# A change to a kernel

A Trainium2 kernel in Tile for eight cores. Each change is traced through the code before it is run; then its result is given, and at the end why.

## The inputs

From the reference program:

~~~python
kernel_name = 'mk_prb_d1_jaxref_r4_43d43f'
_drawn_inputs = setup_float32
def setup_float32(seed: int=0):
    np.random.seed(seed)
    _w = jnp.asarray
    def _L0_attn_setup():
        import jax, jax.numpy as jnp
        import numpy as np
        DIM = 256
        B, S = (4, 1024)
        key = jax.random.key(0)
        ks = jax.random.split(key, 7)
        s = 1.0 / np.sqrt(DIM)
        return {'x': jax.random.normal(ks[0], (B, S, DIM), dtype=jnp.float32), 'wq': jax.random.uniform(ks[1], (DIM, DIM), minval=-s, maxval=s, dtype=jnp.float32), 'bq': jax.random.uniform(ks[2], (DIM,), minval=-s, maxval=s, dtype=jnp.float32), 'wk': jax.random.uniform(ks[3], (DIM, DIM), minval=-s, maxval=s, dtype=jnp.float32), 'bk': jax.random.uniform(ks[4], (DIM,), minval=-s, maxval=s, dtype=jnp.float32), 'wv': jax.random.uniform(ks[5], (DIM, DIM), minval=-s, maxval=s, dtype=jnp.float32), 'bv': jax.random.uniform(ks[6], (DIM,), minval=-s, maxval=s, dtype=jnp.float32)}
    _L0_attn_in = _L0_attn_setup()
    def _L0_ffn_setup():
        import jax, jax.numpy as jnp
        import numpy as np
        ALPHA = 1.0
        key = jax.random.key(0)
        ks = jax.random.split(key, 7)
        B, S, IN, OUT = (8, 2048, 256, 256)
        RANK, DDIM, UDIM = (4, 100, 50)
        return {'hidden_states': jax.random.normal(ks[0], (B, S, IN), dtype=jnp.float32), 'W': jax.random.normal(ks[1], (OUT, IN), dtype=jnp.float32) * 0.02, 'b': jax.random.normal(ks[2], (OUT,), dtype=jnp.float32) * 0.02, 'lora_down': jax.random.normal(ks[3], (RANK, DDIM), dtype=jnp.float32) * 0.1, 'lora_up': jax.random.normal(ks[4], (UDIM, RANK), dtype=jnp.float32) * 0.1, 'down_aux': jax.random.normal(ks[5], (DDIM, IN), dtype=jnp.float32) * 0.03, 'up_aux': jax.random.normal(ks[6], (OUT, UDIM), dtype=jnp.float32) * 0.03}
    _L0_ffn_in = _L0_ffn_setup()
    _d = {'L0_attn_x': _L0_attn_in['x'], 'L0_attn_wq': _L0_attn_in['wq'], 'L0_attn_bq': _L0_attn_in['bq'], 'L0_attn_wk': _L0_attn_in['wk'], 'L0_attn_bk': _L0_attn_in['bk'], 'L0_attn_wv': _L0_attn_in['wv'], 'L0_attn_bv': _L0_attn_in['bv'], 'L0_ffn_W': _L0_ffn_in['W'], 'L0_ffn_b': _L0_ffn_in['b'], 'L0_ffn_lora_down': _L0_ffn_in['lora_down'], 'L0_ffn_lora_up': _L0_ffn_in['lora_up'], 'L0_ffn_down_aux': _L0_ffn_in['down_aux'], 'L0_ffn_up_aux': _L0_ffn_in['up_aux']}
    _x0 = _d['L0_attn_x']
    _d['L0_attn_x'] = jax.random.normal(jax.random.fold_in(jax.random.key(0), 1), (8, 1024, 256), dtype=_x0.dtype)
    del _x0
    return _d
def setup_float32(seed=0):
    import zlib
    import numpy as np
    out = dict(_drawn_inputs(seed))
    spreads = {}
    factors = {'L0_attn_wq': 4.408,
     'L0_attn_bq': 8.0,
     'L0_attn_wk': 4.331,
     'L0_attn_bk': 64.0,
     'L0_ffn_b': 2.923,
     'L0_ffn_lora_down': 2.965,
     'L0_ffn_lora_up': 3.319,
     'L0_ffn_down_aux': 3.093,
     'L0_ffn_up_aux': 3.071,
     'L0_attn_bv': 3.235}
    for name, (base, spread) in spreads.items():
        noise = np.random.default_rng([zlib.crc32(name.encode()), seed]).standard_normal(out[name].shape)
        drawn = base * np.exp(spread * noise) if base else spread * noise
        out[name] = jnp.asarray(drawn.astype(out[name].dtype))
    for name, factor in factors.items():
        out[name] = (out[name] * factor).astype(out[name].dtype)
    return out
def setup_inputs():
    return {k: jnp.asarray(v).astype(jnp.bfloat16) for k, v in setup_float32(0).items()}
~~~

## The kernel

This version passes the check below.

~~~python
import concourse.bass as bass
import concourse.tile as tile
from concourse import mybir
from concourse.libnrt import PhysicalAddress, get_dma_mask_from_physical, logical_to_physical_core_id
from concourse.kernels.custom_comms.mesh import tile_mesh_allgather_device
from concourse.masks import make_identity
BF = mybir.dt.bfloat16
F32 = mybir.dt.float32
ACT = mybir.ActivationFunctionType
ALU = mybir.AluOpType
AX = mybir.AxisListType
ET = mybir.EngineType
NT = 8
D = 256
CO = D // 8
def input_shard_spec():
    cores = ("core_a", "core_b", "hbm")
    return {
        "L0_attn_x": (cores, None, None),
        "L0_attn_wv": (cores, None),
        "L0_ffn_W": (cores, None),
        "L0_ffn_up_aux": (cores, None),
    }
def _route(arm, src_rank, dst_rank):
    first = arm.logical - arm.logical % 8
    src = logical_to_physical_core_id(first + src_rank, arm.node_id_4, trn_type="TRN2")
    dst = logical_to_physical_core_id(first + dst_rank, arm.node_id_4, trn_type="TRN2")
    pa = PhysicalAddress.from_phys(dst, node_id=arm.node_id_4)
    return pa, get_dma_mask_from_physical(src, dst)
CHUNKS = ((0, 2), (2, 2), (4, 2), (6, 1), (7, 1))
SHIFT = 24.0
FP = 16
INV_LO, INV_HI = 1e-20, 1e25
def kernel(tc, ins, outs):
    nc = tc.nc
    x, out = ins["L0_attn_x"], outs[0]
    with (
        tc.tile_pool(name="const", bufs=1) as cp,
        tc.tile_pool(name="work", bufs=3) as wp,
        tc.tile_pool(name="ps", bufs=8, space=bass.MemoryType.PSUM) as ps,
    ):
        x_sb = cp.tile([128, NT, D], BF, name="x_sb")
        wq = cp.tile([128, 2, D], BF, name="wq")
        wk = cp.tile([128, 2, D], BF, name="wk")
        ww = cp.tile([128, D], BF, name="ww")
        bq = cp.tile([128, 2], BF, name="bq")
        lora = cp.tile([128, 2 * 128 + D + CO], BF, name="lora")
        ldT, lu, da, uaT = lora[:, :128], lora[:, 128:256], lora[:, 256 : 256 + D], lora[:, 256 + D :]
        bvb = cp.tile([128, 2, D], BF, name="bvb")
        bb = cp.tile([128, D], F32, name="bb")
        ident = cp.tile([128, 128], BF, name="ident")
        warm = cp.tile([128, 512], BF, name="warm")
        eps = cp.tile([128, 1], F32, name="eps")
        shift = cp.tile([128, 1], F32, name="shift")
        stats = cp.tile([128, NT, 6], F32, name="stats")
        mv = cp.tile([128, NT, 2], F32, name="mv")
        lnv = cp.tile([128, NT], F32, name="lnv")
        rstd = cp.tile([128, NT], F32, name="rstd")
        xn = cp.tile([128, NT, D], BF, name="xn")
        xnT = cp.tile([128, 2, NT * 128], BF, name="xnT")
        A = cp.tile([128, 2, D], BF, name="A")
        cb = cp.tile([128, 2], F32, name="cb")
        GT = cp.tile([128, 2, NT * 128], BF, name="GT")
        lr = cp.tile([128, D + CO], BF, name="lr")
        myT = cp.tile([128, 2, 2 * CO], BF, name="myT")
        allT = cp.tile([128, 8, 2, 2 * CO], BF, name="allT")
        V = cp.tile([128, NT, D + 8], BF, name="V")
        R = cp.tile([128, NT, D], F32, name="R")
        PT = [cp.tile([128, NT, n * 128], BF, name=f"PT{c}") for c, (_, n) in enumerate(CHUNKS)]
        rl = cp.tile([128, NT], F32, name="rl")
        ge = cp.tile([128, NT], F32, name="ge")
        good = cp.tile([128, NT], BF, name="good")
        ones = cp.tile([128, FP], BF, name="ones")
        count = cp.tile([FP, 1], F32, name="count")
        counts = cp.tile([FP, 8], F32, name="counts")
        total_good = cp.tile([FP, 1], F32, name="total_good")
        bad = cp.tile([FP, 1], mybir.dt.int32, name="bad")
        recv = [cp.tile([128, 7, D], BF, name=f"recv{t}") for t in range(NT - 1)]
        near = cp.tile([128, 3, D], BF, name="near")
        far = cp.tile([128, 4, D], BF, name="far")
        o_sb = [cp.tile([128, D], BF, name=f"o{t}") for t in range(NT)]
        out_v = out.rearrange("r (p t) d -> t p r d", p=128)
        def load(eng, tile, name, pat=None, **kw):
            src = ins[name]
            eng.dma_start(out=tile, in_=src.rearrange(pat, **kw) if pat else src[:, :])
        def stat(t):
            nc.vector.bn_stats(stats[:, t], x_sb[:, t])
        def aggr(t):
            nc.vector.bn_aggr(mv[:, t], stats[:, t])
        def rs(h):
            ts = slice(2 * h, 2 * h + 2)
            nc.scalar.activation(lnv[:, ts], mv[:, ts, 1], ACT.Ln, bias=eps[:])
            yield
            nc.scalar.activation(rstd[:, ts], lnv[:, ts], ACT.Exp, scale=-0.5)
            yield
        def norm(t, eng):
            eng.tensor_scalar(xn[:, t], x_sb[:, t], mv[:, t, 0:1], rstd[:, t : t + 1], ALU.subtract, ALU.mult)
        pts = {}
        def trans(t):
            h, u = divmod(t, 2)
            if u == 0:
                pts[h] = ps.tile([128, 2, 2, 128], BF, name="pt", tag="ps")
            for c in range(2):
                nc.tensor.transpose(pts[h][:, c, u], xn[:, t, c * 128 : (c + 1) * 128], ident[:])
        def evac(h, copy):
            copy(xnT[:, :, h * 256 : (h + 1) * 256], pts[h][:].rearrange("p c t s -> p c (t s)"))
        def make_a():
            pa = ps.tile([128, 512], F32, name="pa", tag="ps")
            for i in range(2):
                for oc in range(2):
                    nc.tensor.matmul(
                        pa[:, i * D : (i + 1) * D], wq[:, oc, i * 128 : (i + 1) * 128], wk[:, oc], start=oc == 0, stop=oc == 1
                    )
            nc.scalar.activation(A[:].rearrange("p c o -> p (c o)"), pa[:], ACT.Copy, scale=1.0 / 16)
        def make_cb():
            pcb = ps.tile([128, 512], F32, name="pcb", tag="ps")
            for j in range(2):
                for oc in range(2):
                    nc.tensor.matmul(
                        pcb[:, j : j + 1], wk[:, oc, j * 128 : (j + 1) * 128], bq[:, oc : oc + 1], start=oc == 0, stop=oc == 1
                    )
            nc.scalar.activation(cb[:], pcb[:, :2], ACT.Copy, scale=1.0 / 16)
        def make_w():
            pl = ps.tile([128, 512], F32, name="pl", tag="ps")
            nc.tensor.matmul(pl[:, :D], ldT, da, start=True, stop=True)
            yield
            nc.tensor.matmul(pl[:, D : D + CO], lu, uaT, start=True, stop=True)
            pw = ps.tile([128, 2, 2 * CO], F32, name="pw", tag="ps")
            for ic in range(2):
                nc.tensor.matmul(pw[:, ic], ww[:, ic * 128 : (ic + 1) * 128], ident[:, : 2 * CO], start=ic == 0, stop=False, skip_group_check=True)
            yield
            nc.scalar.copy(lr[:], pl[:, : D + CO])
            yield
            for ic in range(2):
                nc.tensor.matmul(pw[:, ic, CO:], lr[:, ic * 128 : (ic + 1) * 128], lr[:, D:], start=False, stop=True, skip_group_check=True)
            yield
            nc.vector.tensor_copy(myT[:], pw[:])
            cc.remote_dma_broadcast_einops(
                allT[:].rearrange("p r c o -> p r (c o)"),
                myT[:].rearrange("p c o -> p (c o)"),
                remote_sem=cc.sems[NT + 3],
                repeat="R p f -> S p R f",
            )
            yield
            cc.wait_inc(cc.sems[NT + 3], 16, acquire=[allT[:]])
            yield
        def make_g(c):
            cs = slice(c * 256, (c + 1) * 256)
            pg = [ps.tile([128, 512], F32, name="pg", tag="ps") for _ in range(2 if c == 0 else 1)]
            pj = [pg[0][:, :256], pg[-1][:, 256:]]
            for j in range(2):
                for i in range(2):
                    nc.tensor.matmul(pj[j], A[:, i, j * 128 : (j + 1) * 128], xnT[:, i, cs], start=i == 0, stop=i == 1)
            yield
            nc.scalar.activation(GT[:, 0, cs], pj[0], ACT.Identity, bias=cb[:, 0:1])
            yield
            nc.vector.tensor_scalar(GT[:, 1, cs], pj[1], cb[:, 1:2], None, ALU.add)
            yield
        def scores(c, *units):
            t0, n = CHUNKS[c]
            cs = slice(t0 * 128, (t0 + n) * 128)
            for u in units:
                ks = range(u * 4 // n, (u + 1) * 4 // n)
                s = ps.tile([128, 4 // n, n * 128], F32, name="s", tag="ps")
                for k in ks:
                    for j in range(2):
                        nc.tensor.matmul(s[:, k - ks[0]], xnT[:, j, k * 128 : (k + 1) * 128], GT[:, j, cs], start=j == 0, stop=j == 1)
                nc.scalar.activation(PT[c][:, ks[0] : ks[-1] + 1], s[:], ACT.Exp, bias=shift[:])
        def value(h):
            pv = ps.tile([128, 2, D], F32, name="pv", tag="ps")
            for u in range(2):
                t = 2 * h + u
                for i in range(2):
                    nc.tensor.matmul(pv[:, u], xnT[:, i, t * 128 : (t + 1) * 128], allT[:, :, i, :CO], start=i == 0, stop=i == 1)
            yield
            nc.vector.tensor_add(V[:, 2 * h : 2 * h + 2, :D], pv[:], bb[:].unsqueeze(1).broadcast_to([128, 2, D]))
            yield
        def ffn(t):
            pf = ps.tile([128, 512], F32, name="pf", tag="ps")
            for i in range(2):
                nc.tensor.matmul(pf[:, :D], xnT[:, i, t * 128 : (t + 1) * 128], allT[:, :, i, CO:], start=i == 0, stop=i == 1)
            nc.vector.tensor_add(R[:, t], pf[:, :D], x_sb[:, t])
        with (
            tc.manual_schedule(engines={ET.PE, ET.Activation, ET.DVE, ET.Pool, ET.SP}),
            tc.collective(replica_groups=[list(range(8))], shared_outs=[r[:] for r in (*recv, near, far, counts, allT)], sems=NT + 4) as cc,
        ):
            def attend(t):
                c = max(i for i, (t0, _) in enumerate(CHUNKS) if t0 <= t)
                u = t - CHUNKS[c][0]
                po = ps.tile([128, 512], F32, name="po", tag="ps")
                for k in range(NT):
                    nc.tensor.matmul(
                        po[:, : D + 1], PT[c][:, k, u * 128 : (u + 1) * 128], V[:, k, : D + 1], start=k == 0, stop=k == NT - 1
                    )
                nc.vector.reciprocal(rl[:, t : t + 1], po[:, D : D + 1])
                nc.vector.scalar_tensor_tensor(o_sb[t][:], po[:, :D], rl[:, t : t + 1], R[:, t], ALU.mult, ALU.add)
                for arm in tc.SwitchCoreId([ET.Pool, ET.SP], n=128):
                    rank = arm.logical % 8
                    if rank == 0:
                        if t == 0:
                            cc.wait_entry_barrier(synchronizes=[])
                        nc.sync.dma_start(out=out_v[t, :, 0], in_=o_sb[t][:])
                        groups = ((1, 8, cc.sems[t]),) if t < NT - 1 else ((1, 4, cc.sems[t]), (4, 8, cc.sems[NT + 1]))
                        for lo, hi, sem in groups:
                            total = sum(_route(arm, r, 0)[1].bit_count() for r in range(lo, hi))
                            dst = recv[t][:] if t < NT - 1 else (near if lo == 1 else far)[:]
                            cc.wait_inc(sem, total, acquire=[dst])
                            nc.sync.dma_start(out=out_v[t, :, lo:hi], in_=dst)
                    else:
                        pa, mask = _route(arm, rank, 0)
                        if t < NT - 1:
                            dst, sem = recv[t][:, rank - 1], cc.sems[t]
                        elif rank < 4:
                            dst, sem = near[:, rank - 1], cc.sems[t]
                        else:
                            dst, sem = far[:, rank - 4], cc.sems[NT + 1]
                        cc.remote_dma(
                            dst,
                            o_sb[t][:],
                            remote_sem=sem,
                            pid=pa.pnc,
                            routing_id=pa.rid,
                            dma_engine_mask=mask,
                            local_sem=cc.sems[NT],
                        )
            nc.scalar.preload_act_table_set("natural_log_exp_and_others")
            xr = x.rearrange("b (p t) d -> p (b t) d", p=128)
            def load_x(lo):
                nc.sync.dma_start(out=x_sb[:, lo : lo + 2], in_=xr[:, lo : lo + 2])
            nc.vector.memset(warm[:], 0.0)
            nc.vector.memset(lora[:], 0.0)
            load(nc.gpsimd, uaT[:50], "L0_ffn_up_aux", "o u -> u o")
            load(nc.gpsimd, ldT[:100, :4], "L0_ffn_lora_down", "r d -> d r")
            load(nc.gpsimd, lu[:50, :4], "L0_ffn_lora_up")
            load_x(0), load_x(2)
            load(nc.sync, wq[:], "L0_attn_wq", "(c p) i -> p c i", p=128)
            load(nc.sync, wk[:], "L0_attn_wk", "(c p) i -> p c i", p=128)
            load_x(4)
            load(nc.sync, da[:100], "L0_ffn_down_aux")
            load(nc.sync, bq[:], "L0_attn_bq", "(c p) -> p c", p=128)
            load(nc.sync, ww[:CO], "L0_attn_wv")
            load(nc.sync, ww[CO : 2 * CO], "L0_ffn_W")
            load_x(6)
            nc.sync.dma_start(out=bvb[:, 0], in_=ins["L0_attn_bv"][:].unsqueeze(0).broadcast_to([128, D]))
            nc.sync.dma_start(out=bvb[:, 1], in_=ins["L0_ffn_b"][:].unsqueeze(0).broadcast_to([128, D]))
            make_identity(nc, ident[:])
            nc.gpsimd.memset(ww[64:128], 0.0)
            nc.gpsimd.memset(V[:, :, D : D + 1], 1.0)
            nc.gpsimd.memset(ones[:], 1.0)
            nc.vector.memset(eps[:], 1e-5)
            nc.vector.memset(shift[:], -SHIFT)
            dummy = ps.tile([128, 512], F32, name="dummy", tag="ps")
            for _ in range(8):
                nc.tensor.matmul(dummy[:], warm[:, :128], warm[:], start=True, stop=True)
            r0, r1, r2, r3 = map(rs, range(4))
            g0, g1, g2, g3 = map(make_g, range(4))
            v0, v1, v2, v3 = map(value, range(4))
            we = make_w()
            stat(0), stat(1), aggr(0), aggr(1)
            next(r0), next(r0)
            stat(2), stat(3), aggr(2), aggr(3)
            next(r1), next(r1)
            make_a()
            norm(0, nc.vector), norm(1, nc.vector)
            trans(0), trans(1)
            stat(4)
            make_cb()
            norm(2, nc.vector)
            aggr(4)
            evac(0, nc.vector.tensor_copy)
            norm(3, nc.vector)
            next(we)
            next(g0), next(g0), next(g0)
            trans(2), trans(3)
            evac(1, nc.vector.tensor_copy)
            stat(5), aggr(5)
            next(we)
            next(we)
            next(r2), next(r2)
            stat(6)
            scores(0, 0)
            next(g1)
            next(we)
            next(g1)
            norm(4, nc.vector), norm(5, nc.gpsimd)
            next(we)
            next(g1)
            nc.gpsimd.tensor_add(bb[:], bvb[:, 0], bvb[:, 1])
            scores(0, 1)
            trans(4), trans(5)
            evac(2, nc.vector.tensor_copy)
            stat(7), aggr(6), aggr(7)
            scores(1, 0)
            next(r3), next(r3)
            norm(6, nc.vector), norm(7, nc.gpsimd)
            next(we)
            scores(1, 1)
            trans(6), trans(7)
            evac(3, nc.vector.tensor_copy)
            scores(0, 2)
            next(g2), next(g2), next(g2)
            next(v0), next(v0)
            scores(0, 3)
            next(v1), next(v1)
            scores(1, 2)
            next(v2), next(v2)
            next(v3), next(v3)
            scores(1, 3)
            ffn(0)
            attend(0)
            ffn(1)
            attend(1)
            scores(2, 0)
            ffn(2)
            attend(2)
            scores(2, 1)
            next(g3), next(g3), next(g3)
            ffn(3)
            attend(3)
            scores(2, 2, 3)
            ffn(4)
            attend(4)
            scores(3, 0, 1)
            ffn(5)
            attend(5)
            scores(4, 0)
            ffn(6)
            attend(6)
            scores(4, 1)
            ffn(7)
            attend(7)
            nc.vector.tensor_scalar(ge[:], rl[:], INV_LO, None, ALU.is_ge)
            nc.vector.scalar_tensor_tensor(good[:], rl[:], INV_HI, ge[:], ALU.is_le, ALU.mult)
            pg = ps.tile([128, 512], F32, name="pgood", tag="ps")
            nc.tensor.matmul(pg[:FP, :NT], ones[:], good[:], start=True, stop=True)
            nc.vector.tensor_reduce(count[:], pg[:FP, :NT], AX.X, ALU.add)
            cc.remote_dma_broadcast_einops(
                counts[:].unsqueeze(2), count[:], remote_sem=cc.sems[NT + 2], repeat="R p f -> S p R f"
            )
            cc.wait_inc(cc.sems[NT + 2], 16, acquire=[counts[:]])
            for arm in tc.SwitchCoreId([ET.Pool], n=128):
                rank = arm.logical % 8
                if rank:
                    sent = NT * _route(arm, rank, 0)[1].bit_count()
                    cc.wait_inc(cc.sems[NT], sent, acquire_for_writing=[o[:] for o in o_sb], block_collective=True)
            nc.vector.tensor_reduce(total_good[:], counts[:], AX.X, ALU.add)
            nc.vector.tensor_scalar(bad[:], total_good[:], 8 * NT * 128 - 0.5, None, ALU.is_lt)
        verdict = nc.values_load(bad[0:1, 0:1], min_val=0, max_val=1)
        with tc.If(verdict > 0):
            o_all = cp.tile([128, NT, D], BF, name="o_all")
            every = cp.tile([128, 8, NT * D], BF, name="every")
            for t in range(NT):
                qs = slice(t * 128, (t + 1) * 128)
                ss = [ps.tile([128, 512], F32, name="se", tag="ps") for _ in range(2)]
                mx = wp.tile([128, 2], F32, name="mx")
                nm = wp.tile([128, 1], F32, name="nm")
                for n in range(2):
                    for j in range(2):
                        nc.tensor.matmul(ss[n][:], GT[:, j, qs], xnT[:, j, n * 512 : (n + 1) * 512], start=j == 0, stop=j == 1)
                    nc.vector.tensor_reduce(mx[:, n : n + 1], ss[n][:], AX.X, ALU.max)
                nc.vector.tensor_reduce(nm[:], mx[:], AX.X, ALU.max, negate=True)
                P = wp.tile([128, 1024], BF, name="P")
                l = wp.tile([128, 2], F32, name="l")
                for n in range(2):
                    nc.scalar.activation(P[:, n * 512 : (n + 1) * 512], ss[n][:], ACT.Exp, bias=nm[:], accum_out=l[:, n : n + 1])
                pt = ps.tile([128, 8, 128], BF, name="pte", tag="ps")
                for k in range(NT):
                    nc.tensor.transpose(pt[:, k], P[:, k * 128 : (k + 1) * 128], ident[:])
                PTe = wp.tile([128, 8, 128], BF, name="PTe")
                nc.vector.tensor_copy(PTe[:], pt[:])
                po = ps.tile([128, 512], F32, name="poe", tag="ps")
                for k in range(NT):
                    nc.tensor.matmul(po[:, :D], PTe[:, k], V[:, k, :D], start=k == 0, stop=k == NT - 1)
                ri = wp.tile([128, 1], F32, name="ri")
                nc.vector.tensor_reduce(ri[:], l[:], AX.X, ALU.add)
                nc.vector.reciprocal(ri[:], ri[:])
                nc.vector.scalar_tensor_tensor(o_all[:, t], po[:, :D], ri[:], R[:, t], ALU.mult, ALU.add)
            tile_mesh_allgather_device(
                tc, every[:], o_all[:].rearrange("p t d -> p (t d)"), "R p f -> S p R f", replica_groups=[list(range(8))]
            )
            nc.sync.dma_start(out=out.rearrange("r (p t) d -> p r (t d)", p=128), in_=every[:])
~~~

## The check

Each version is built for the chip and then run in the instruction-level simulator with its race detector on. The run must end, and the outputs must be finite and agree with the reference within bounds. A version can fail by a data race, a semaphore race, a deadlock, NaN or inf, wrong values, a read of memory that it has not written, or a refusal by the build. The simulator fills memory that was never written with NaN and refuses most reads of bytes that still belong to an earlier tile. Tile gives a tile its slot at its first write; tiles of one tag take their slots in the order in which the code first writes them, while other ready work may be reordered; a deadlock over slots is found when the kernel is built.

## Change 1, to the kernel above

~~~diff
--- before.py
+++ after.py
@@ -17,7 +17,6 @@
     cores = ("core_a", "core_b", "hbm")
     return {
         "L0_attn_x": (cores, None, None),
-        "L0_attn_wv": (cores, None),
         "L0_ffn_W": (cores, None),
         "L0_ffn_up_aux": (cores, None),
     }
@@ -42,6 +41,7 @@
         x_sb = cp.tile([128, NT, D], BF, name="x_sb")
         wq = cp.tile([128, 2, D], BF, name="wq")
         wk = cp.tile([128, 2, D], BF, name="wk")
+        wv = cp.tile([128, 2, D], BF, name="wv")
         ww = cp.tile([128, D], BF, name="ww")
         bq = cp.tile([128, 2], BF, name="bq")
         lora = cp.tile([128, 2 * 128 + D + CO], BF, name="lora")
@@ -62,8 +62,9 @@
         cb = cp.tile([128, 2], F32, name="cb")
         GT = cp.tile([128, 2, NT * 128], BF, name="GT")
         lr = cp.tile([128, D + CO], BF, name="lr")
-        myT = cp.tile([128, 2, 2 * CO], BF, name="myT")
-        allT = cp.tile([128, 8, 2, 2 * CO], BF, name="allT")
+        wvT = cp.tile([128, 2, D], BF, name="wvT")
+        myT = cp.tile([128, 2, CO], BF, name="myT")
+        allT = cp.tile([128, 8, 2, CO], BF, name="allT")
         V = cp.tile([128, NT, D + 8], BF, name="V")
         R = cp.tile([128, NT, D], F32, name="R")
         PT = [cp.tile([128, NT, n * 128], BF, name=f"PT{c}") for c, (_, n) in enumerate(CHUNKS)]
@@ -120,19 +121,25 @@
                         pcb[:, j : j + 1], wk[:, oc, j * 128 : (j + 1) * 128], bq[:, oc : oc + 1], start=oc == 0, stop=oc == 1
                     )
             nc.scalar.activation(cb[:], pcb[:, :2], ACT.Copy, scale=1.0 / 16)
+        def make_wvT():
+            pw = ps.tile([128, 2, 2, 128], F32, name="pwv", tag="ps")
+            for ic in range(2):
+                for oc in range(2):
+                    nc.tensor.matmul(pw[:, ic, oc], wv[:, oc, ic * 128 : (ic + 1) * 128], ident[:], start=True, stop=True)
+            nc.scalar.copy(wvT[:].rearrange("p c o -> p (c o)"), pw[:].rearrange("p c o i -> p (c o i)"))
         def make_w():
             pl = ps.tile([128, 512], F32, name="pl", tag="ps")
             nc.tensor.matmul(pl[:, :D], ldT, da, start=True, stop=True)
             yield
             nc.tensor.matmul(pl[:, D : D + CO], lu, uaT, start=True, stop=True)
-            pw = ps.tile([128, 2, 2 * CO], F32, name="pw", tag="ps")
+            pw = ps.tile([128, 2, CO], F32, name="pw", tag="ps")
             for ic in range(2):
-                nc.tensor.matmul(pw[:, ic], ww[:, ic * 128 : (ic + 1) * 128], ident[:, : 2 * CO], start=ic == 0, stop=False, skip_group_check=True)
+                nc.tensor.matmul(pw[:, ic], ww[:, ic * 128 : (ic + 1) * 128], ident[:, :CO], start=ic == 0, stop=False, skip_group_check=True)
             yield
             nc.scalar.copy(lr[:], pl[:, : D + CO])
             yield
             for ic in range(2):
-                nc.tensor.matmul(pw[:, ic, CO:], lr[:, ic * 128 : (ic + 1) * 128], lr[:, D:], start=False, stop=True, skip_group_check=True)
+                nc.tensor.matmul(pw[:, ic], lr[:, ic * 128 : (ic + 1) * 128], lr[:, D:], start=False, stop=True, skip_group_check=True)
             yield
             nc.vector.tensor_copy(myT[:], pw[:])
             cc.remote_dma_broadcast_einops(
@@ -154,7 +161,10 @@
             yield
             nc.scalar.activation(GT[:, 0, cs], pj[0], ACT.Identity, bias=cb[:, 0:1])
             yield
-            nc.vector.tensor_scalar(GT[:, 1, cs], pj[1], cb[:, 1:2], None, ALU.add)
+            if c == 0:
+                nc.scalar.activation(GT[:, 1, cs], pj[1], ACT.Identity, bias=cb[:, 1:2])
+            else:
+                nc.vector.tensor_scalar(GT[:, 1, cs], pj[1], cb[:, 1:2], None, ALU.add)
             yield
         def scores(c, *units):
             t0, n = CHUNKS[c]
@@ -171,14 +181,14 @@
             for u in range(2):
                 t = 2 * h + u
                 for i in range(2):
-                    nc.tensor.matmul(pv[:, u], xnT[:, i, t * 128 : (t + 1) * 128], allT[:, :, i, :CO], start=i == 0, stop=i == 1)
+                    nc.tensor.matmul(pv[:, u], xnT[:, i, t * 128 : (t + 1) * 128], wvT[:, i], start=i == 0, stop=i == 1)
             yield
             nc.vector.tensor_add(V[:, 2 * h : 2 * h + 2, :D], pv[:], bb[:].unsqueeze(1).broadcast_to([128, 2, D]))
             yield
         def ffn(t):
             pf = ps.tile([128, 512], F32, name="pf", tag="ps")
             for i in range(2):
-                nc.tensor.matmul(pf[:, :D], xnT[:, i, t * 128 : (t + 1) * 128], allT[:, :, i, CO:], start=i == 0, stop=i == 1)
+                nc.tensor.matmul(pf[:, :D], xnT[:, i, t * 128 : (t + 1) * 128], allT[:, :, i], start=i == 0, stop=i == 1)
             nc.vector.tensor_add(R[:, t], pf[:, :D], x_sb[:, t])
         with (
             tc.manual_schedule(engines={ET.PE, ET.Activation, ET.DVE, ET.Pool, ET.SP}),
@@ -229,23 +239,22 @@
                 nc.sync.dma_start(out=x_sb[:, lo : lo + 2], in_=xr[:, lo : lo + 2])
             nc.vector.memset(warm[:], 0.0)
             nc.vector.memset(lora[:], 0.0)
+            make_identity(nc, ident[:])
+            nc.gpsimd.memset(ww[CO:128], 0.0)
+            nc.gpsimd.memset(V[:, :, D : D + 1], 1.0)
+            load(nc.gpsimd, lu[:50, :4], "L0_ffn_lora_up")
+            load(nc.gpsimd, ldT[:100, :4], "L0_ffn_lora_down", "r d -> d r")
             load(nc.gpsimd, uaT[:50], "L0_ffn_up_aux", "o u -> u o")
-            load(nc.gpsimd, ldT[:100, :4], "L0_ffn_lora_down", "r d -> d r")
-            load(nc.gpsimd, lu[:50, :4], "L0_ffn_lora_up")
             load_x(0), load_x(2)
             load(nc.sync, wq[:], "L0_attn_wq", "(c p) i -> p c i", p=128)
             load(nc.sync, wk[:], "L0_attn_wk", "(c p) i -> p c i", p=128)
-            load_x(4)
-            load(nc.sync, da[:100], "L0_ffn_down_aux")
+            load_x(4), load_x(6)
+            load(nc.sync, wv[:], "L0_attn_wv", "(c p) i -> p c i", p=128)
             load(nc.sync, bq[:], "L0_attn_bq", "(c p) -> p c", p=128)
-            load(nc.sync, ww[:CO], "L0_attn_wv")
-            load(nc.sync, ww[CO : 2 * CO], "L0_ffn_W")
-            load_x(6)
             nc.sync.dma_start(out=bvb[:, 0], in_=ins["L0_attn_bv"][:].unsqueeze(0).broadcast_to([128, D]))
             nc.sync.dma_start(out=bvb[:, 1], in_=ins["L0_ffn_b"][:].unsqueeze(0).broadcast_to([128, D]))
-            make_identity(nc, ident[:])
-            nc.gpsimd.memset(ww[64:128], 0.0)
-            nc.gpsimd.memset(V[:, :, D : D + 1], 1.0)
+            load(nc.sync, da[:100], "L0_ffn_down_aux")
+            load(nc.sync, ww[:CO], "L0_ffn_W")
             nc.gpsimd.memset(ones[:], 1.0)
             nc.vector.memset(eps[:], 1e-5)
             nc.vector.memset(shift[:], -SHIFT)
@@ -269,41 +278,44 @@
             aggr(4)
             evac(0, nc.vector.tensor_copy)
             norm(3, nc.vector)
-            next(we)
-            next(g0), next(g0), next(g0)
+            make_wvT()
+            next(g0)
             trans(2), trans(3)
+            stat(5), aggr(5)
+            next(g0), next(g0)
             evac(1, nc.vector.tensor_copy)
-            stat(5), aggr(5)
+            next(r2)
+            next(v0)
+            stat(6), stat(7)
+            next(r2)
+            scores(0, 0)
+            next(g1)
+            norm(4, nc.vector), aggr(6), norm(5, nc.vector), aggr(7)
+            next(r3)
+            next(g1)
+            next(r3)
+            scores(0, 1)
+            next(v1)
+            trans(4), trans(5)
+            next(g1)
+            evac(2, nc.vector.tensor_copy)
+            norm(6, nc.vector), norm(7, nc.vector)
+            nc.gpsimd.tensor_add(bb[:], bvb[:, 0], bvb[:, 1])
+            scores(1, 0)
+            trans(6), trans(7)
+            next(v0)
+            evac(3, nc.vector.tensor_copy)
+            next(we), next(we), next(we)
+            scores(1, 1)
+            scores(0, 2)
             next(we)
             next(we)
-            next(r2), next(r2)
-            stat(6)
-            scores(0, 0)
-            next(g1)
             next(we)
-            next(g1)
-            norm(4, nc.vector), norm(5, nc.gpsimd)
-            next(we)
-            next(g1)
-            nc.gpsimd.tensor_add(bb[:], bvb[:, 0], bvb[:, 1])
-            scores(0, 1)
-            trans(4), trans(5)
-            evac(2, nc.vector.tensor_copy)
-            stat(7), aggr(6), aggr(7)
-            scores(1, 0)
-            next(r3), next(r3)
-            norm(6, nc.vector), norm(7, nc.gpsimd)
-            next(we)
-            scores(1, 1)
-            trans(6), trans(7)
-            evac(3, nc.vector.tensor_copy)
-            scores(0, 2)
+            next(v1)
+            next(v2), next(v2)
+            scores(0, 3)
             next(g2), next(g2), next(g2)
-            next(v0), next(v0)
-            scores(0, 3)
-            next(v1), next(v1)
             scores(1, 2)
-            next(v2), next(v2)
             next(v3), next(v3)
             scores(1, 3)
             ffn(0)
~~~

### Trace

1. The diff, hunk by hunk.
 - `input_shard_spec` drops `L0_attn_wv`, so every core sees all [256, 256] of it.
 - New tile `wv` [128, 2, D] and new tile `wvT` [128, 2, D], both BF. `myT` shrinks to [128, 2, CO] and `allT` to [128, 8, 2, CO].
 - New `make_wvT` takes one PSUM tile of tag `ps`. In `make_w`, `pw` becomes [128, 2, CO].
 - `make_g`: for c == 0 the second half of GT goes to the Scalar engine.
 - `value` reads `wvT[:, i]`; `ffn` reads `allT[:, :, i]`.
 - Loads are reordered, `ww` holds only FFN rows, and the Pool memset becomes `ww[CO:128]`.
 - The body is reordered; `norm` 5 and 7 move to DVE; the `next` calls move.

2. Does `wv` get written before its read? `load(nc.sync, wv[:], "L0_attn_wv", "(c p) i -> p c i", p=128)` turns 256 rows into c=2, p=128, i=256, which is the tile's shape. The first reader is `make_wvT`, later in the code, and Tile orders it after the DMA.

3. Is `wvT` the right matrix? For ic=0, oc=1, lhsT is `wv[:, 1, 0:128]`, rows o=128..255 and columns i=0..127. A matmul gives lhsT.T @ rhs, so with `ident` the output is [i, o] at `pw[:, 0, 1]`. The copy flattens (c o i) to 512 columns, and `wvT` flattens to 2*256 = 512, so `wvT[p, c, o] = wv[o, c*128+p]`. `value` contracts over i with N=256. The values match what the gathered `allT[:, :, i, :CO]` gave, rank by rank.

4. Is `pwv` safe in one bank? 2*2*128 fp32 is 2048 bytes, exactly a bank. Each of its four matmuls has start=True. The Trainium skill's PSUM page says such a matmul clears the written-bits of the whole bank but not the data. No later matmul accumulates there, so all four blocks survive.

5. Does `pw` still accumulate properly? The ic=0 matmul with start=True writes columns 0..31 and clears the bank's bits. The ic=1 matmul without start meets clear bits at columns 32..63 and overwrites. The two `lr` matmuls then meet set bits and add. `pl[:, :288]` goes to `lr` with D + CO = 288 columns. The rhs `lr[:, D:]` has 32 columns, equal to `pw[:, ic]`. The sum is W^T plus the low-rank term, as needed.

6. What do rows 32..127 of `ww` hold? The matmul reads 128 partitions. The DMA `ww[:CO]` fills 0..31, and the memset `ww[CO:128]` must fill 32..127. `ident[:, :CO]` has zero rows there, but zero times NaN is NaN, so the memset is necessary. Its bytes cover the gap, so there is no unwritten read, provided the instruction is accepted.

7. Is that memset legal? Before: `nc.gpsimd.memset(ww[64:128], 0.0)`, start 64, 64 partitions. Now: start 32, 96 partitions, thus quadrants 1, 2 and 3 in one engine operand. The operand carries one start address and one active-channel count. The start is 32-aligned, but the range begins at an odd quadrant and crosses into the upper half. All other engine writes in the printed body start at partition 0; the 50- and 100-row pieces are written by DMA. So this is the one engine operand with a start other than 0, and the only one whose length is greater than what an aligned power-of-two block at its start holds (32 at start 32, where 64 at start 64 fits). The Trainium skill does not say how many partitions may follow start 32. The suspicion stays open; no printed line closes it.

8. Gathered operand. `allT[:].rearrange("p r c o -> p r (c o)")` is [128, 8, 64], and `myT` flattens to 64. The wait stays `cc.wait_inc(cc.sems[NT + 3], 16, acquire=[allT[:]])`. `ffn` reads `allT[:, :, i]`, 8 x 32 = 256 columns in rank order, matching the sharded rows of W.

9. Are all six steps of `make_w` run? New calls: three together after `evac(3)`, then three after `scores(0, 2)`. Steps 1 to 3 are the `pl` matmul, the second `pl` matmul with `pw`, and the `lr` copy. Steps 4 to 6 are the additions, the send and the wait. All precede `ffn(0)`, the first reader of `allT`.

10. Normalization order. `next(r2)` twice needs mv 4 and 5; `aggr(4)` and `aggr(5)` come earlier. `norm(4)` and `norm(5)` follow both. `aggr(6)` and `aggr(7)` precede `next(r3)` twice, and `norm(6)`, `norm(7)` come after that. `stat(6), stat(7)` precede their aggregates. Nothing is read early.

11. Attention reads. `scores(0, 0)` needs GT columns 0..255, finished by the third `next(g0)`, and key tiles 0 and 1 from `evac(0)`. `scores(0, 1)` and `next(g1)` need tiles 2 and 3 from `evac(1)`. `scores(1, 0)` follows the third `next(g1)`. `scores(0, 2)` follows `evac(2)`; `scores(0, 3)` follows `evac(3)`. The last pair, `next(v3)` twice, precedes `attend(0)`.

12. Does a slot cycle appear? Tiles of tag `ps` in first-write order: dummy, pa, pt0, pcb, pwv, two pg, pt1 (8), pv0 (9), s (10), pg1 (11), s (12), pv1 (13), pt2 (14), s (15), pt3 (16), pl (17), pw (18), s (19), s (20), pv2 (21). With eight slots, tile 17 needs one that an earlier tile has freed; even pv0's reader, the second `next(v0)`, stands before `next(we)`, and its DVE add needs only PE work before pl and the Pool sum `bb`. Tile 21 likewise needs a freed slot, and even pv1's reader, the second `next(v1)`, stands before `next(v2)`. Tile 26, `scores(1, 3)`, needs a freed slot too, and even pw's is freed by the earlier `myT` copy. No engine waits on an instruction behind it.

13. `bb`: the Pool `tensor_add` is written before the second `next(v0)`, its first reader, and after both bias loads. For c == 0 the two Scalar reads are in separate PSUM tiles with `cb` written earlier.

14. SBUF growth is small: `wv` and `wvT` add 1024 bytes each per partition, and `myT` and `allT` shrink.

15. Forecast. Data flow, written-bits, slots and semaphore waits all close on printed lines. What remains is the operand `ww[CO:128]`, 96 partitions from partition 32, a shape that no other engine operand of the kernel has. It depends on no schedule, so a refusal at build would come before any run. The forecast leans to that refusal, with a real chance that the builder accepts the range and the version passes.

Verdict before the run: the build refuses it (chance of passing: 42 in 100).

### Result

The version was refused by the build.

~~~text
AssertionError: Memset output 0 (ww_107) accesses 96 partitions starting at partition 32; an SBUF/PSUM operand of a non-DMA instruction must start at partition 0 (up to 128 partitions), 64 (up to 64) or 32 or 96 (up to 32)
~~~

## Trying a fix

Step 7 found this fault. The message's 96 partitions from partition 32 are `ww[CO:128]`, with `CO` = 32, and start 32 allows 32. The repair must still zero rows 32 to 127, so it uses two operands: 32 rows from 32 and 64 rows from 64.

~~~diff
--- before.py
+++ after.py
@@ -241,5 +241,6 @@
             nc.vector.memset(lora[:], 0.0)
             make_identity(nc, ident[:])
-            nc.gpsimd.memset(ww[CO:128], 0.0)
+            nc.gpsimd.memset(ww[CO:64], 0.0)
+            nc.gpsimd.memset(ww[64:128], 0.0)
             nc.gpsimd.memset(V[:, :, D : D + 1], 1.0)
             load(nc.gpsimd, lu[:50, :4], "L0_ffn_lora_up")
~~~

Both operands fit the limits that the message prints. Together they cover rows 32 to 127 without overlap, and the load of `ww[:CO]` fills the other 32 rows, so the matmul reads no NaN. The patch adds one Pool instruction and no space. The remaining risk is a fault that the refusal hid in the reordered body, such as a slot cycle; a recount of the `ps` tiles found none, so a pass is likely. Chance of passing: 88 in 100.

The patched version passed the check.

The run confirms that the build accepts both operands and that the reordered body behind the refusal passes the check, the slot order included; the patched version was not run on a chip. The patch cures the fault for the check: the same rows are still zeroed, no wait is added for order, and every part of the change stays. It gives up only one more Pool instruction. The printed code shows no other place to mend.

## Why change 1 failed

The rule comes from the message: an operand of a non-DMA instruction is limited in length by its start partition, and an aligned start alone is not enough. Before the change, two loaded blocks filled the rows below 64 of `ww`, so the memset could begin at 64 and fit. With the `L0_attn_wv` block gone, the zeroed part grew down to `CO` and was written as one range.

On a chip. The build refuses this version, so no program exists and nothing reaches a chip.

The trace in hindsight. Step 7 decided it: it compared the new operand with the old one and left the doubt open. It had no printed rule for the length, so the forecast of a refusal rested on a suspicion, which the message turned into a fact. Recounted, the 26 `ps` tiles of step 12, the 1024 bytes of step 14 and the six steps of `make_w` in step 9 agree with the code. The patched version differs only in this memset and passed, which agrees with the closures of steps 2 to 6 and 8 to 14 as far as the check goes.

To carry over. When a change moves or widens the partition range of an SBUF or PSUM operand of a non-DMA instruction, as it did for this memset, compute the new start partition and partition count. By the message the start must be 0 (up to 128 partitions), 64 (up to 64), or 32 or 96 (up to 32).
